# A change to a kernel

A Trainium2 kernel in Tile. Each change is traced through the code before it is run; then its result is given, and at the end why.

## The inputs

From the reference program:

~~~python
kernel_name = 'mk_xattn_seq_d2_seqx_r2_b4c051'
~~~

The reference program's inputs, by name, type and shape:

~~~text
x: float32 [4, 1024, 512]
ctx_1024: float32 [4, 64, 512]
L0_xattn_Wq_s: float32 [16, 512, 32]
L0_xattn_bq_s: float32 [16, 32]
L0_xattn_Wk_s: float32 [16, 512, 32]
L0_xattn_bk_s: float32 [16, 32]
L0_xattn_Wv_s: float32 [16, 512, 32]
L0_xattn_bv_s: float32 [16, 32]
L0_xattn_W1: float32 [512, 512]
L0_xattn_b1: float32 [512]
L0_xattn_g1: float32 [512]
L0_xattn_be1: float32 [512]
L0_xattn_Wq_c: float32 [16, 512, 32]
L0_xattn_bq_c: float32 [16, 32]
L0_xattn_Wk_c: float32 [16, 512, 32]
L0_xattn_bk_c: float32 [16, 32]
L0_xattn_Wv_c: float32 [16, 512, 32]
L0_xattn_bv_c: float32 [16, 32]
L0_xattn_W2: float32 [512, 512]
L0_xattn_b2: float32 [512]
L0_xattn_g2: float32 [512]
L0_xattn_be2: float32 [512]
L0_xattn_g3: float32 [512]
L0_xattn_be3: float32 [512]
L0_xattn_Wf1: float32 [512, 2048]
L0_xattn_bf1: float32 [2048]
L0_xattn_Wf2: float32 [2048, 512]
L0_xattn_bf2: float32 [512]
L1_xattn_Wt: float32 [512, 512]
L1_xattn_bt: float32 [512]
L1_xattn_Wv: float32 [512, 512]
L1_xattn_bv: float32 [512]
L1_xattn_Wg: float32 [512, 1024]
L1_xattn_bg: float32 [512]
L1_xattn_gamma: float32 [512]
L1_xattn_beta: float32 [512]
~~~

## The kernel

This version passes the check below. Parts that the changes do not touch are left out, as marked.

~~~python
import math
from contextlib import ExitStack
import concourse.bass as bass
import concourse.tile as tile
from concourse import mybir
from concourse._compat import with_exitstack
from concourse.masks import make_identity
F32 = mybir.dt.float32
FR = mybir.dt.float32r
AF = mybir.ActivationFunctionType
ALU = mybir.AluOpType
AX = mybir.AxisListType
PSUM = bass.MemoryType.PSUM
DRAM = bass.MemoryType.DRAM
P = 128
B, T, C, H = 4, 1024, 512, 16
DH = C // H
S = 64
FF = 4 * C
NC = C // P
NF = FF // P
TG = 512
NJ = TG // P
NG = T // TG
NT = T // P
HG = P // DH
EPS = 1e-5
QSCALE = math.sqrt(DH)
# ... lines 29 to 34 stand in the diff
ROWS = ["b1", "b2", "bv_c", "bf2", "gamma", "beta", "bg", "bv1"]
def raw(ap):
    return ap.bitcast(F32)
@with_exitstack
def decoder_then_fusion(ctx: ExitStack, tc: tile.TileContext, x, ctxT, cols, rows,
                        Wq_s, Wk_s, Wv_s, W1, Wq_c, Wk_c, Wv_c, W2, Wf1, Wf2,
                        Wt, WvT, WgT, out):
    nc = tc.nc
    const = ctx.enter_context(tc.tile_pool(name="const", reuse_waits="tile", bufs=1))
    small = ctx.enter_context(tc.tile_pool(name="small", reuse_waits="tile", bufs=8))
    dram = ctx.enter_context(tc.tile_pool(name="dram", bufs=1, space=DRAM))
    def chunks(w):
        return w.rearrange("(c p) n -> p c n", p=P)
    def load_row(pool, name, eng=None):
        i = ROWS.index(name)
        t = pool.tile([P, C], F32, tag=f"row_{name}", name=f"row_{name}")
        (eng or nc.scalar).dma_start(t, rows[i : i + 1, :].to_broadcast([P, C]))
        return t
    def split(hi, lo, src, uid, lo_eng=None):
        nc.scalar.copy(hi, src)
        (lo_eng or nc.vector).tensor_tensor(lo, src, hi, ALU.subtract)
    def split_biased(hi, lo, src, bias):
        nc.scalar.activation(hi, src, AF.Identity, bias=bias)
        nc.vector.scalar_tensor_tensor(lo, src, bias, hi, ALU.add, ALU.subtract)
    def load_split(pool, stage, w, name, sign=1.0, eng=None, tag="stage", width=C):
        k, n = w.shape[0] // P, w.shape[1]
        hi = pool.tile([P, k, n], FR, tag=f"{name}_hi", name=f"{name}_hi")
        lo = pool.tile([P, k, n], FR, tag=f"{name}_lo", name=f"{name}_lo")
        for c in range(k):
            for m in range(0, n, C):
                st = stage.tile([P, width], F32, tag=tag, name=f"st_{name}_{c}_{m}")[:, :C]
                (eng or nc.sync).dma_start(st, chunks(w)[:, c, m : m + C])
                at = slice(m, m + C)
                nc.scalar.activation(hi[:, c, at], st, AF.Copy, scale=sign)
                if sign == 1.0:
                    nc.vector.tensor_tensor(lo[:, c, at], st, hi[:, c, at], ALU.subtract)
                else:
                    nc.vector.scalar_tensor_tensor(lo[:, c, at], st, sign, hi[:, c, at],
                                                   ALU.mult, ALU.subtract)
        return hi, lo
    def products(ps, a, b, n_terms, a_at, b_at, extra=None):
        last = n_terms - 1
        for c in range(n_terms):
            for k, (i, j) in enumerate(((0, 0), (0, 1), (1, 0))):
                nc.tensor.matmul(ps, a_at(a[i], c), b_at(b[j], c), start=c == 0 and k == 0,
                                 stop=extra is None and c == last and k == 2)
        if extra is not None:
            nc.tensor.matmul(ps, extra[0], extra[1], start=False, stop=True)
    def product_steps(psum_of, a, b, a_at, b_at, width, end):
        held = {}
        def step(c):
            if c == 0:
                held["ps"] = psum_of()
            for k, (i, j) in enumerate(((0, 0), (0, 1), (1, 0))):
                nc.tensor.matmul(held["ps"], a_at(a()[i], c), b_at(b()[j], c),
# ... lines 90 to 96 stand in the diff
        streams = [s for s in streams if s]
        left = [sum(t for t, _ in s) or 1 for s in streams]
        total, at = list(left), [0] * len(streams)
        while any(i < len(s) for i, s in zip(at, streams)):
            k = min((k for k in range(len(streams)) if at[k] < len(streams[k])),
                    key=lambda k: (1 - left[k] / total[k]) / speed[k])
            t, f = streams[k][at[k]]
            if sooner[k]:
                with tc.high_priority(offset=sooner[k]):
                    f()
            else:
                f()
            left[k] -= t
            at[k] += 1
    ident = const.tile([P, P], F32, tag="ident", name="ident")
    make_identity(nc, ident)
    ident_r = const.tile([P, P], FR, tag="ident_r", name="ident_r")
# ... lines 114 to 119 left out
    for i, name in enumerate(("bq_s", "bq_c")):
        nc.vector.tensor_scalar(nbq[:, i * NC : (i + 1) * NC],
                                colv[:, COL_AT[name] : COL_AT[name] + NC], -1.0, None, ALU.mult)
    def col(name, c):
        at = COL_AT[name] + c
        return colv[:, at : at + 1]
    def moments(src, uid):
        stats = small.tile([P, nc.vector.BN_STATS_DIM], F32, tag="stats", name=f"stats_{uid}")
        nc.vector.bn_stats(stats, src)
# ... lines 129 to 134 left out
    def normalise(dst, src, uid):
        mean, rstd = moments(src, uid)
        nc.vector.tensor_scalar(dst, src, mean, rstd, ALU.subtract, ALU.mult)
    def normalised_T(parts, tiles, g, be, uid, new_psum):
        for c in range(NC):
            tp = new_psum(f"tpn_{uid}_{c}")
            for j, t in enumerate(tiles):
                nc.tensor.transpose(tp[:, j * P : (j + 1) * P], t[:, c * P : (c + 1) * P], ident)
            nc.scalar.activation(tp, tp, AF.Identity, bias=col(be, c), scale=col(g, c))
            split(parts[0][:, c, :], parts[1][:, c, :], tp, f"{uid}_{c}")
    groups = [(b, n) for b in range(B) for n in range(NG)]
    def dram_tiles(name, keys, shape):
        return {k: dram.tile(shape, F32, tag=f"{name}_{'_'.join(map(str, k))}",
                             name=f"{name}_{'_'.join(map(str, k))}") for k in keys}
    q_dram, k_dram = (dram_tiles(f"{w}d", [(b, n, g) for b, n in groups for g in range(NC)],
                                 [2 * DH, HG * TG]) for w in "qk")
    v_dram = dram_tiles("vd", [(b,) for b in range(B)], [P, NT, C])
    av_dram = dram_tiles("avd", [(b, n, g) for b, n in groups for g in range(NC)], [P, TG])
    den_dram = dram_tiles("dend", groups, [H, TG])
    inv_dram = dram_tiles("invd", groups, [H, TG])
    tiles_all = [(b, i) for b in range(B) for i in range(NT)]
# ... lines 156 to 158 left out
    side_dram = dram.tile([3, B, C], F32, tag="side_d", name="side_d")
    gate_bias_dram = dram.tile([1, C], F32, tag="gb_d", name="gb_d")
    agree0_dram = dram.tile([1, B], F32, tag="a0_d", name="a0_d")
    kc_dram = dram.tile([P, NC * B * S], F32, tag="kc_d", name="kc_d")
    vc_dram = dram.tile([B * S, C], F32, tag="vc_d", name="vc_d")
    def setup(psum, rows_pool, stage_pool):
# ... lines 165 to 170 left out
        def halve(pool, name, tag=None):
            parts = [pool.tile([P, NC, C], FR, tag=f"{tag or name}{k}", name=f"{name}{k}") for k in range(2)]
            for c in range(NC):
                split(parts[0][:, c], parts[1][:, c], held[name][:, c], f"{name}_{c}")
            held[name] = parts
        def halve_small(name, src):
            shape = [P, NC, src.shape[-1]]
            parts = [rows_pool.tile(shape, FR, tag=f"{name}{k}", name=f"{name}{k}") for k in range(2)]
            nc.vector.tensor_copy(parts[0], src)
            nc.vector.tensor_tensor(parts[1], src, parts[0], ALU.subtract)
            held[name] = parts
        def put(ps, m, bias, dst, uid):
# ... lines 183 to 187 left out
            nc.sync.dma_start(dst, out_row[:m])
        def across(a, m, w, bias, dst, uid):
            return product_steps(lambda: psum(f"psp_{uid}")[:m], lambda: held[a], lambda: held[w],
                                 lambda t, c: t[:, c, :], lambda t, c: t[:, c, :], C,
                                 lambda ps: put(ps, m, bias, dst, uid))
        def across_raw(a, m, w, bias, dst, uid):
            def step(c):
                if c == 0:
                    held["ps"] = psum(f"psp_{uid}")[:m]
                nc.tensor.matmul(held["ps"], held[a][:, c, :], held[w][:, c, :], start=c == 0, stop=c == NC - 1)
                if c == NC - 1:
                    put(held["ps"], m, bias, dst, uid)
            return [(4 * C, lambda c=c: step(c)) for c in range(NC)]
        def matrix(pool):
            def loads():
                load("wt", Wt)
                load("wgt", WgT[:C])
                row("bg")
                row("bv1")
                row("bv_c")
                bt = rows_pool.tile([P, NC, 1], F32, tag="bt", name="bt")
                nc.vector.tensor_copy(bt.rearrange("p c n -> p (c n)"), colv[:, COL_AT["bt"] : COL_AT["bt"] + NC])
                halve_small("bt", bt)
# ... lines 211 to 215 left out
            def merged(ps, o):
                parts = [rows_pool.tile([P, C], FR, tag=f"wm{k}", name=f"wm{k}_{o}") for k in range(2)]
                split(parts[0], parts[1], ps, f"wm_{o}")
                for k in range(2):
                    nc.sync.dma_start(wm_dram[:, k, o], raw(parts[k]))
            steps = [(0, loads), (0, split_loads)]
            for o in range(NC):
                steps += product_steps(lambda o=o: psum(f"pm_{o}"), lambda: held["wt"], lambda: held["wgt"],
                                       lambda w, c, o=o: w[:, c, o * P : (o + 1) * P],
                                       lambda w, c: w[:, c, :], C, lambda ps, o=o: merged(ps, o))
            return steps + across("bt", 1, "wgt", "bg", gate_bias_dram, "b")
        def context(pool):
            def load_context():
                held["kcT"] = pool.tile([P, NC, B * S], F32, tag="kcT", name="kcT_a")
                held["ct"] = [pool.tile([P, NC, B * S], FR, tag=f"ct{k}", name=f"ct{k}") for k in range(2)]
                held["pooled"] = rows_pool.tile([P, NC, B], F32, tag="pooled", name="pooled")
                for c in range(NC):
                    st = rows_pool.tile([P, C], F32, tag="side", name=f"st_ct_{c}", bufs=2)[:, : B * S]
                    nc.scalar.dma_start(st, ctxT[c * P : (c + 1) * P, :])
                    split(held["ct"][0][:, c], held["ct"][1][:, c], st, f"ct_{c}")
                    nc.vector.tensor_reduce(held["pooled"][:, c], st.rearrange("p (b s) -> p b s", s=S),
                                            AX.X, ALU.add)
                nc.vector.tensor_scalar(held["pooled"], held["pooled"], 1.0 / S, None, ALU.mult)
            def weight(name, w):
                parts = [pool.tile([P, NC, C], FR, tag=f"w{k}", name=f"{name}{k}") for k in range(2)]
                for c in range(NC):
                    st = rows_pool.tile([P, C], F32, tag="side", name=f"st_{name}_{c}", bufs=2)
                    nc.scalar.dma_start(st, chunks(w)[:, c])
                    split(parts[0][:, c], parts[1][:, c], st, f"{name}_{c}")
                held[name] = parts
            def keys(ps, g):
# ... lines 247 to 249 left out
            steps = [(0, load_context), (0, lambda: weight("wkc", Wk_c))]
            for g in range(NC):
                steps += product_steps(
                    lambda g=g: psum(f"pkc_{g}")[:, : B * S], lambda: held["wkc"], lambda: held["ct"],
                    lambda w, c, g=g: w[:, c, g * P : (g + 1) * P], lambda t, c: t[:, c, :], B * S,
                    lambda ps, g=g: keys(ps, g))
            steps.append((0, lambda: weight("wvc", Wv_c)))
            for i in range(B * S // P):
                steps += product_steps(
# ... lines 259 to 261 left out
            return steps
        def vision():
            def project():
                ps = psum("pvp")
                for o in range(NC):
                    for c in range(NC):
                        nc.tensor.matmul(ps[:, o * B : (o + 1) * B], held["wvT"][:, c, o * P : (o + 1) * P],
                                         held["pooled"][:, c, :], start=c == 0, stop=c == NC - 1)
                vpT = rows_pool.tile([P, NC, B], F32, tag="vpT", name="vpT")
                for o in range(NC):
                    nc.vector.tensor_scalar(vpT[:, o, :], ps[:, o * B : (o + 1) * B], col("bv1", o), None,
                                            ALU.add)
                held["vpT"] = vpT
            def constant():
                ps = psum("pag0")
                for c in range(NC):
                    nc.tensor.matmul(ps[:1, :B], col("bt", c), held["vpT"][:, c, :], start=c == 0,
                                     stop=c == NC - 1)
                agree0 = rows_pool.tile([1, B], F32, tag="agree0", name="agree0")
                nc.vector.tensor_copy(agree0, ps[:1, :B])
                nc.sync.dma_start(agree0_dram, agree0)
            steps = [(16, project)] + across_raw("pooled", B, "wvT", "bv1", side_dram[0], "v")
            steps.append((0, lambda: load("wt", Wt)))
            steps += across_raw("vpT", B, "wgv", None, side_dram[1], "g") + [(16, constant)]
            return steps + across_raw("vpT", B, "wt", None, side_dram[2], "a")
        return matrix, context, vision
    def self_attention(ph):
        QST, KST = 3, 4
        STACK_ORDER = ["qs2", "ks0", "ks1", "qs0", "qs1", "ks2", "ks3"]
        stacks = {}
        for w in STACK_ORDER:
            stk = ph.enter_context(tc.tile_pool(name=f"stk_{w}", reuse_waits="tile", bufs=1))
# ... lines 294 to 304 stand in the diff
        xp = fronts_of.enter_context(tc.tile_pool(name="xp_a", reuse_waits="tile", bufs=4))
# ... lines 306 to 312 stand in the diff
                                fill=MASKED, base=0, pattern=[[-1, P]], channel_multiplier=1)
        reach = cst.tile([P, P], F32, tag="reach", name="reach")
        nc.gpsimd.memset(reach, -FAR)
        nc.gpsimd.affine_select(out=reach, in_=reach, compare_op=ALU.is_ge, fill=FAR, base=0,
                                pattern=[[1, P]], channel_multiplier=-1)
        ones = cst.tile([P, DH], F32, tag="ones", name="ones")
        nc.gpsimd.memset(ones, 1.0)
        KS, KM = 3 * DH, 3 * DH + 2
        q_stacks = [stacks[f"qs{i}"] for i in range(QST)]
        k_stacks = [stacks[f"ks{i}"] for i in range(KST)]
# ... lines 323 to 330 stand in the diff
            hs = []
            def load(j):
                i = n * NJ + j
                t = xp.tile([P, C], F32, tag="x", name=f"x_{b}_{i}")
                nc.sync.dma_start(t, x[b, i * P : (i + 1) * P, :])
                normalise(t, t, f"{uid}_{j}")
                hs.append(t)
            def turn():
                parts = [xnp.tile([P, NC, TG], FR, tag=f"xn{n}_{k}", name=f"xn{k}_{uid}") for k in range(2)]
# ... lines 340 to 345 stand in the diff
            t = wp.tile([P, 2, NC, w], FR, tag=f"w{w}", name=f"w{which}_{i}", bufs=None if w == P else 1)
            if (which, i) in slices:
                nc.sync.dma_start(raw(t), slices[which, i])
                return t
            src, sign = sources[which]
            st = ptp.tile([P, 2, TG], F32, tag="pT", name=f"st_{which}_{i}")
            st = st.rearrange("p a b -> p (a b)")[:, : NC * w].rearrange("p (c n) -> p c n", c=NC)
            nc.sync.dma_start(st, chunks(src)[:, :, i * w : (i + 1) * w])
            nc.scalar.activation(t[:, 0], st, AF.Copy, scale=sign)
            nc.vector.scalar_tensor_tensor(t[:, 1], st, sign, t[:, 0], ALU.mult, ALU.subtract)
            slices[which, i] = dram.tile([P, 2, NC, w], F32, tag=f"w{which}{i}", name=f"w{which}{i}")
            nc.sync.dma_start(slices[which, i], raw(t))
            return t
        ws = {}
        def values(b, n, half):
            def load():
                if n == 0:
                    ws["v"] = weight_slice("v", half, C // 2)
            def end(ps, j):
                v = outp.tile([P, C // 2], F32, tag="vout", name=f"vout_{b}_{n}_{half}_{j}")
                nc.scalar.copy(v, ps)
                nc.sync.dma_start(v_dram[b,][:, n * NJ + j, half * (C // 2) : (half + 1) * (C // 2)], v)
            steps = [(0, load)]
            for j in range(NJ):
                steps += product_steps(
                    lambda j=j: psum(f"pv_{b}_{n}_{half}_{j}")[:, : C // 2],
                    lambda: xn[b, n], lambda: [ws["v"][:, 0], ws["v"][:, 1]],
                    lambda a, c, j=j: a[:, c, j * P : (j + 1) * P], lambda w, c: w[:, c, :], C // 2,
                    lambda ps, j=j: end(ps, j))
            return steps
        def project(b, n, g):
            steps = []
            for which, to in (("k", k_dram), ("q", q_dram)):
                def load(which=which):
                    if n == 0:
                        ws[which, g] = weight_slice(which, g, P)
                def end(ps, which=which, to=to):
                    parts = [qkp.tile([P, TG], FR, tag=f"part{k}", name=f"{which}{k}_{b}_{n}_{g}")
# ... lines 384 to 406 stand in the diff
                    slot = k_held.index(key)
                else:
                    slot = next(i for i in order if k_held[i] not in used)
                    k_held[slot] = key
                    stack, src = raw(k_stacks[slot]), k_dram[b, m, g]
                    flat = stack.rearrange("p r t -> p (r t)")
                    nc.sync.dma_start(flat[DH : 3 * DH], src)
                    nc.sync.dma_start(flat[:DH], src[:DH])
# ... lines 415 to 440 stand in the diff
                    nc.vector.tensor_reduce(dst, sc, AX.X, ALU.min)
# ... lines 442 to 459 stand in the diff
            for k in range(2):
# ... lines 461 to 482 stand in the diff
                    k = min(m, 2)
                    at = (r + i) % 2
# ... lines 485 to 563 stand in the diff
                pieces.append(matrix(late_pool("matrix")))
            elif u == first_late + 1:
                close_late()
                pieces.append(context(late_pool("context")))
# ... lines 568 to 578 stand in the diff
            close_late()
    def cross_attention(ph):
        def pool(name, bufs=1, **kw):
            return ph.enter_context(tc.tile_pool(name=f"{name}_x", bufs=bufs, reuse_waits="tile", **kw))
        w1p, rowp, hp, wqp, xnp, wts = pool("w1"), pool("row"), pool("hp", 4), pool("wq"), pool("xn"), pool("wts")
        sap, avp, xp = pool("sa", side="right"), pool("av", 2, side="right"), pool("xp", 12, side="right")
        ps_mm = ph.enter_context(tc.tile_pool(name="ps_mm_x", reuse_waits="tile", bufs=3, space=PSUM))
        ps_tp = ph.enter_context(tc.tile_pool(name="ps_tp_x", reuse_waits="tile", bufs=1, space=PSUM))
        ps_av = ph.enter_context(tc.tile_pool(name="ps_av_x", reuse_waits="tile", bufs=2, space=PSUM))
        ps_sc = ph.enter_context(tc.tile_pool(name="ps_sc_x", reuse_waits="tile", bufs=2, space=PSUM))
        def psum(name):
            return ps_mm.tile([P, TG], F32, tag="mm", name=name)
        w1 = load_split(w1p, xp, W1, "w1", tag="x")
        b1, b2 = load_row(rowp, "b1"), load_row(wts, "b2")
        big = ph.enter_context(tc.tile_pool(name="big_x", reuse_waits="tile", bufs=1))
        ptp = ph.enter_context(tc.tile_pool(name="pt_x", reuse_waits="tile", bufs=3))
        def parts_of(name, uid, bufs=1):
            pool = {"qT": big, "sa": sap, "xn": xnp}[name]
            return [pool.tile([P, NC, TG], FR, tag=f"{name}{k}", name=f"{name}{k}_{uid}", bufs=bufs)
                    for k in range(2)]
        sas, state = {}, {}
        def self_parts(b, n):
            uid = f"x{b}_{n}"
            flat = "h (a t) -> (h a) t"
            def invert():
                dens = small.tile([P, H * TG // P], F32, tag="dens", name=f"dens_{uid}", bufs=2)
                nc.sync.dma_start(dens, den_dram[b, n].rearrange(flat, t=H * TG // P))
                nc.vector.reciprocal(dens, dens)
                nc.sync.dma_start(inv_dram[b, n].rearrange(flat, t=H * TG // P), dens)
                sas[b, n] = parts_of("sa", uid)
            def divide(g):
                inv = avp.tile([P, TG], F32, tag="inv", name=f"inv_{uid}_{g}")
                src = inv_dram[b, n].rearrange("(g r) t -> g r t", r=HG)
                for r in range(HG):
                    nc.sync.dma_start(inv[r * DH : (r + 1) * DH],
                                      src[g, r : r + 1].to_broadcast([DH, TG]))
                av = avp.tile([P, TG], F32, tag="sav", name=f"sav_{uid}_{g}")
                nc.sync.dma_start(av, av_dram[b, n, g])
                nc.gpsimd.tensor_tensor(av, av, inv, ALU.mult)
                sa = sas[b, n]
                split_biased(sa[0][:, g, :], sa[1][:, g, :], av, col("bv_s", g))
            return [(0, invert)] + [(1, lambda g=g: divide(g)) for g in range(NC)]
        def self_end(b, n):
            uid = f"x{b}_{n}"
            xs, hs, held = [], [], {}
            def load(j):
# ... lines 625 to 628 left out
                xs.append(t)
            def added(ps, j):
# ... lines 631 to 635 left out
                hs.append(h)
            def turn(c):
# ... lines 638 to 641 left out
                tp = psum(f"tpn_{uid}_{c}")
                for j, t in enumerate(hs):
                    nc.tensor.transpose(tp[:, j * P : (j + 1) * P], t[:, c * P : (c + 1) * P], ident)
                nc.scalar.activation(tp, tp, AF.Identity, bias=col("be2", c), scale=col("g2", c))
                split(xn[0][:, c, :], xn[1][:, c, :], tp, f"{uid}_{c}")
# ... lines 647 to 649 left out
            loads = [(0, lambda j=j: load(j)) for j in range(NJ)]
# ... lines 651 to 663 left out
            return self_parts(b, n) + loads, adds, turns, queries
        def cross(b, n):
            xs, qT = state[b, n]
            keys = kbd[b % 2]
            HH = H // 2
            held = {}
            def spread_keys():
                for r in range(HG):
                    at = slice(r * DH, (r + 1) * DH)
                    block = [t[at, :, r * S : (r + 1) * S] for t in keys]
                    nc.vector.tensor_copy(block[0], kcT[at, :, b, :])
                    nc.vector.tensor_tensor(block[1], kcT[at, :, b, :], block[0], ALU.subtract)
            def scores(j, half):
                uid = f"c{b}_{n * NJ + j}_{half}"
                sc = ps_sc.tile([P, HH, S], F32, tag="sc", name=f"sc_{uid}")
                flat = sc.rearrange("p h s -> p (h s)")
                for k in range(2):
                    g = half * 2 + k
                    products(flat[:, k * HG * S : (k + 1) * HG * S], qT, keys, 1,
                             lambda t, c: t[:, g, j * P : (j + 1) * P], lambda t, c: t[:, g, :])
                top = small.tile([P, HH], F32, tag="topc", name=f"top_{uid}", bufs=2)
                nc.vector.tensor_reduce(top, sc, AX.X, ALU.min)
                pr = ptp.tile([P, HH, S], F32, tag="p", name=f"p_{uid}")
                den = small.tile([P, HH], F32, tag="denc", name=f"den_{uid}", bufs=2)
                if half:
                    nc.vector.tensor_scalar(top, top, QSCALE, None, ALU.mult)
                    for h in range(HH):
                        nc.scalar.activation(pr[:, h], sc[:, h], AF.Exp, scale=-QSCALE,
                                             bias=top[:, h : h + 1], accum_out=den[:, h : h + 1])
                else:
                    nc.vector.tensor_tensor(pr, sc, top.unsqueeze(2).to_broadcast([P, HH, S]), ALU.subtract)
                    nc.scalar.activation(pr, pr, AF.Exp, scale=-QSCALE)
                    nc.vector.tensor_reduce(den, pr, AX.X, ALU.add)
                inv = small.tile([P, HH], F32, tag="invc", name=f"inv_{uid}", bufs=2)
                nc.vector.reciprocal(inv, den)
                nc.gpsimd.tensor_tensor(pr, pr, inv.unsqueeze(2).to_broadcast([P, HH, S]), ALU.mult)
                held[j, half] = pr
            def turn(j, half):
                uid = f"c{b}_{n * NJ + j}_{half}"
                pr = held.pop((j, half)).rearrange("p h s -> p (h s)")
                tp = ps_tp.tile([P, TG], F32, tag="tp", name=f"tpp_{uid}")
# ... lines 705 to 709 left out
            def weigh(j, half):
                uid = f"c{b}_{n * NJ + j}_{half}"
                if half == 0:
                    held["av", j] = ps_av.tile([P, TG], F32, tag="av", name=f"av_{uid}")
                av, pT = held["av", j], held["pT", j, half]
# ... lines 715 to 719 left out
                if half:
                    ca = [ptp.tile([P, NC, P], FR, tag=f"ca{k}", name=f"ca{k}_{uid}", bufs=2)
                          for k in range(2)]
                    flat = [t.rearrange("p c q -> p (c q)") for t in ca]
# ... lines 724 to 730 left out
                return product_steps(lambda: ps_av.tile([P, C], F32, tag="av", name=f"po_c{b}_{n * NJ + j}"),
                                     lambda: held["ca", j], lambda: w2,
                                     lambda a, c: a[:, c, :], lambda w, c: w[:, c, :], C,
                                     lambda ps: added(ps, j))
            steps = [(0, spread_keys)] if n == 0 else []
# ... lines 736 to 753 left out
        for b in range(B):
            for k in range(2):
                src = vc_dram[b * S : (b + 1) * S, :].rearrange("s (n r d) -> s n r d", r=2, d=DH)
# ... lines 757 to 766 left out
        for k, at in enumerate(groups):
# ... lines 768 to 773 left out
    def feed_forward(ph):
        def pool(name, bufs=1, **kw):
            return ph.enter_context(tc.tile_pool(name=f"{name}_f", bufs=bufs, reuse_waits="tile", **kw))
# ... lines 777 to 792 left out
        def weight(which, f):
# ... lines 794 to 800 left out
            st = gz.tile([P, C], F32, tag="g", name=f"st_wf{which}_{f}")
            eng = nc.scalar if which == 1 else nc.sync
# ... lines 803 to 810 left out
            else:
                slices[which, f] = dram.tile([P, 2, C], F32, tag=f"wf{which}d{f}", name=f"wf{which}d{f}")
                nc.sync.dma_start(slices[which, f], raw(t))
            return t
        def front(b, n):
# ... lines 816 to 822 left out
            def turn(c):
# ... lines 824 to 827 left out
                tp = psum_tp(f"tpn_{uid}_{c}")
# ... lines 829 to 839 left out
        def spare(kept, name):
# ... lines 841 to 843 left out
        def feed(b, n, xn, turns):
# ... lines 845 to 855 left out
            def hidden(ps, f):
                h = t512.tile([P, TG], F32, tag="hT", name=f"hT_{uid}_{f}")
                nc.scalar.activation(h, ps, AF.Relu, bias=col("bf1", f))
                parts = [t512.tile([P, TG], FR, tag=f"hs{i}", name=f"hs{i}_{uid}_{f}") for i in range(2)]
# ... lines 860 to 862 left out
            def first(f):
# ... lines 864 to 870 left out
            def second(f):
                def step(j):
                    if f == 0:
                        acc.append(ps_acc.tile([P, C], F32, tag="acc", name=f"acc_{uid}_{j}"))
                    for m, (i0, i1) in enumerate(((0, 0), (0, 1), (1, 0))):
                        nc.tensor.matmul(acc[j], held[f][i0][:, j * P : (j + 1) * P], w[2, f][:, i1],
                                         start=f == 0 and m == 0, stop=f == NF - 1 and m == 2)
                    if f == NF - 1:
                        end(j)
# ... lines 880 to 889 left out
            steps = [(0, begin)]
# ... lines 891 to 898 left out
        def gates(b, n):
            steps = []
            for j in range(NJ):
                i, held = n * NJ + j, {}
                uid = f"o{b}_{i}"
                def turn(i=i, held=held, uid=uid):
                    tp = bank("mm" if i in kept_tiles(b) else "tp", f"tp_{uid}")
# ... lines 906 to 969 left out
        loads, turns, xn = front(*groups[0])
        run(loads + turns)
        loads, turns, xn_next = front(*groups[1])
# ... lines 973 to 1009 left out
_OUT = (B, T, C)
def kernel(**inputs):
# ... lines 1012 to 1034 left out
    args = [nc.dram_tensor(k, v.shape, mybir.dt.from_np(v.dtype), kind="ExternalInput").ap()
            for k, v in arrays.items()]
    args.append(nc.dram_tensor("out_0", _OUT, F32, kind="ExternalOutput").ap())
# ... lines 1038 to 1041 left out
~~~

## The check

Each version is built for the chip and then run in the instruction-level simulator with its race detector on. The run must end, and the outputs must be finite and agree with the reference within bounds. A version can fail by a data race, a semaphore race, a deadlock, NaN or inf, wrong values, a read of memory that it has not written, or a refusal by the build. The simulator fills memory that was never written with NaN and refuses most reads of bytes that still belong to an earlier tile. Tile gives a tile its slot at its first write; tiles of one tag take their slots in the order in which the code first writes them, while other ready work may be reordered; a deadlock over slots is found when the kernel is built. The race detector takes semaphore waits and drains, with what follows from them, as order. Queue order serves between TensorE's matmuls and transposes, except in the row-tile case below; on another engine it does not order a compute instruction's write after an earlier compute instruction's read, whatever the distance. It also counts as data races, when nothing orders them, two engines on one PSUM bank and 32-partition quadrant, reads included; two matmuls from different row tiles of one tiling mode into one bank and quadrant; and two Pool instructions in which different Q7 cores both read or both write the same 16 partitions, the cores being counted from each operand's start partition. A wait on an engine's compute instruction covers its earlier compute instructions. Most reads of SBUF or PSUM bytes last written under another tensor's name are refused, padding included.

## Change 1, to the kernel above

~~~diff
--- before.py
+++ after.py
@@ -29,6 +29,7 @@
 MASKED = 1e38
 FAR = 1e37
 TOP = 3e38
+Z = {'s': 4, 'f': 0, 'st': 3, 'av': 1, 'tpm': 's', 'den': 'st', 'main': 1.0, 'ahead0': 1.3, 'ahead1': 1.3, 'phi0': 10, 'phi1': 10, 'dv': [], 'tpl': 6, 'fill': 1.0, 'so0': 0, 'so1': 0, 'so2': 0, 'den_at': -2, 'o3': [0, 3, 1, 2], 'o9': [0, 7, 1, 6, 2, 5, 4, 3], 'o5': [0, 5, 1, 4, 2, 3], 'o7': [0, 2, 1, 3, 7, 4, 5, 6], 'val': {(0, 1): (1, 0), (1, 1): (0, 1), (2, 1): (1, 1)}, 'lat': [0.5, 0.8, 0.5, 0], 'pt': 4, 'per': 1, 'den_add': 'p', 'dve': 1}
 COLS = ["bq_s", "bk_s", "bv_s", "g1", "be1", "g2", "be2", "bq_c", "bk_c", "g3", "be3", "bt", "bv1", "bf1"]
 COL_AT = {name: NC * i for i, name in enumerate(COLS)}
 NCOLS = NC * (len(COLS) - 1) + NF
@@ -90,7 +91,11 @@
                                  start=c == 0 and k == 0, stop=c == NC - 1 and k == 2)
             if c == NC - 1:
                 end(held["ps"])
-        return [(3 * width, lambda c=c: step(c)) for c in range(NC)]
+        per = Z["per"]
+        def steps(c):
+            for i in range(c, c + per):
+                step(i)
+        return [(3 * width * per, lambda c=c: steps(c)) for c in range(0, NC, per)]
     def run(*streams, speed=None, sooner=None):
         speed = [v for v, s in zip(speed or [1.0] * len(streams), streams) if s]
         sooner = [v for v, s in zip(sooner or [0] * len(streams), streams) if s]
@@ -294,11 +299,13 @@
             stacks[w] = stk.tile([P, HG, TG], FR, tag=w, name=w)
         cst = ph.enter_context(tc.tile_pool(name="cst_a", reuse_waits="tile", bufs=1))
         outp = ph.enter_context(tc.tile_pool(name="out_a", reuse_waits="tile", bufs=2))
-        vp = ph.enter_context(tc.tile_pool(name="v_a", reuse_waits="tile", bufs=3))
-        ptp = ph.enter_context(tc.tile_pool(name="pt_a", reuse_waits="tile", bufs=4))
-        ps_s = ph.enter_context(tc.tile_pool(name="ps_s", reuse_waits="tile", bufs=4, space=PSUM))
-        ps_st = ph.enter_context(tc.tile_pool(name="ps_st", reuse_waits="tile", bufs=3, space=PSUM))
-        ps_av = ph.enter_context(tc.tile_pool(name="ps_av", reuse_waits="tile", bufs=1, space=PSUM))
+        vp = ph.enter_context(tc.tile_pool(name="v_a", reuse_waits="tile", bufs=2))
+        ptp = ph.enter_context(tc.tile_pool(name="pt_a", reuse_waits="tile", bufs=Z["pt"]))
+        ps_s = ph.enter_context(tc.tile_pool(name="ps_s", reuse_waits="tile", bufs=Z["s"], space=PSUM))
+        ps_st = ph.enter_context(tc.tile_pool(name="ps_st", reuse_waits="tile", bufs=Z["st"], space=PSUM)) if Z["st"] else None
+        ps_av = ph.enter_context(tc.tile_pool(name="ps_av", reuse_waits="tile", bufs=Z["av"], space=PSUM))
+        ps_f = ph.enter_context(tc.tile_pool(name="ps_f", reuse_waits="tile", bufs=Z["f"], space=PSUM)) if Z["f"] else None
+        ps_of = {"s": (ps_s, "s"), "st": (ps_st, "st") if ps_st else (ps_s, "s"), "f": (ps_f, "f"), "av": (ps_av, "av")}
         fronts_of = ExitStack()
         ph.push(fronts_of)
         wp = fronts_of.enter_context(tc.tile_pool(name="w_a", reuse_waits="tile", bufs=4))
@@ -306,7 +313,7 @@
         xnp = fronts_of.enter_context(tc.tile_pool(name="xn_a", reuse_waits="tile", bufs=1))
         qkp = fronts_of.enter_context(tc.tile_pool(name="qk_a", reuse_waits="tile", bufs=2))
         def psum(name):
-            return ps_s.tile([P, TG], F32, tag="s", name=name)
+            return (ps_f or ps_s).tile([P, TG], F32, tag="f" if ps_f else "s", name=name)
         mask = cst.tile([P, TG], F32, tag="mask", name="mask")
         nc.gpsimd.memset(mask, 0.0)
         nc.gpsimd.affine_select(out=mask[:, TG - P :], in_=mask[:, TG - P :], compare_op=ALU.is_ge,
@@ -323,8 +330,8 @@
         def ones_rows():
             for t in k_stacks:
                 nc.gpsimd.memset(raw(t[KS:KM]), 1.0)
-        AHEAD = 3
-        LATENCY = [0.8, 1.2, 0.0]
+        AHEAD = 4
+        LATENCY = Z["lat"]
         xn = {}
         def front(b, n):
             uid = f"s{b}_{n}"
@@ -340,6 +347,14 @@
                 normalised_T(parts, hs, "g1", "be1", uid, psum)
                 xn[b, n] = parts
             return [(0, lambda j=j: load(j)) for j in range(NJ)], [(4 * TG, turn)]
+        def tiles_of(b, g):
+            return [(0, 1, 2, 3), (4, 5, 6, 7)] if (b, g) == (0, 0) else [(0, 1, 6, 7), (2, 3, 4, 5)]
+        def columns(tiles, n):
+            at = [j for j, tile in enumerate(tiles) if tile // NJ == n]
+            if not at:
+                return None
+            first = tiles[at[0]] % NJ
+            return slice(at[0] * P, (at[-1] + 1) * P), slice(first * P, (first + len(at)) * P)
         sources = {"k": (Wk_s, 1.0), "q": (Wq_s, -1.0), "v": (Wv_s, 1.0)}
         slices = {}
         def weight_slice(which, i, w):
@@ -384,23 +399,27 @@
                              for k in range(2)]
                     bias = col("bk_s", g) if which == "k" else nbq[:, g : g + 1]
                     split_biased(parts[0], parts[1], ps, bias)
-                    for k in range(2):
-                        dst = to[b, n, g][k * DH : (k + 1) * DH].rearrange("d (r t) -> r d t", t=TG)
-                        nc.sync.dma_start(dst, raw(parts[k]))
+                    moves = [(to[b, n, g], slice(0, TG), slice(0, TG))] if which == "k" else [
+                        (to[b, h, g], *shared) for h, tiles in enumerate(tiles_of(b, g))
+                        if (shared := columns(tiles, n))]
+                    for dram_tile, at, src in moves:
+                        for k in range(2):
+                            dst = dram_tile[k * DH : (k + 1) * DH].rearrange("d (r t) -> r d t", t=TG)
+                            nc.sync.dma_start(dst[:, :, at], raw(parts[k])[:, src])
                 steps.append((0, load))
                 steps += product_steps(
                     lambda which=which: psum(f"p{which}_{b}_{n}_{g}"),
                     lambda which=which: [ws[which, g][:, 0], ws[which, g][:, 1]], lambda: xn[b, n],
                     lambda a, c: a[:, c, :], lambda a, c: a[:, c, :], TG, end)
             return steps
-        units = [(b, g, n) for b in range(B) for g in range(NC) for n in range(NG)]
+        units = [(b, g, h, tiles) for b in range(B) for g in range(NC) for h, tiles in enumerate(tiles_of(b, g))]
         order = list(range(KST))
-        k_at, k_held, q_at, v_at = {}, [None] * KST, {}, {}
+        k_at, k_held, q_at, v_at, v_held = {}, [None] * KST, {}, {}, set()
         def keys_of(u):
-            b, g, n = units[u]
-            return [(b, g, m) for m in range(n + 1)]
+            b, g, _, tiles = units[u]
+            return [(b, g, m) for m in range(tiles[-1] // NJ + 1)]
         def load_stacks(u, since):
-            b, g, n = units[u]
+            b, g, h, _ = units[u]
             used = {k for w in range(since, u + 1) for k in keys_of(w)}
             for m, key in enumerate(keys_of(u)):
                 if key in k_held:
@@ -415,26 +434,32 @@
                 order.remove(slot)
                 order.append(slot)
                 k_at[u, m] = k_stacks[slot]
-            v_at[u] = vp.tile([P, NT, P], F32, tag="v", name=f"v_{u}")
-            keys = (n + 1) * NJ
-            nc.sync.dma_start(v_at[u][:, :keys], v_dram[b,][:, :keys, g * P : (g + 1) * P])
+            if (b, g) not in v_at:
+                v_at[b, g] = vp.tile([P, NT, P], F32, tag="v", name=f"v_{b}_{g}")
+            new = [key[2] for key in keys_of(u) if key not in v_held]
+            v_held.update(keys_of(u))
+            if new:
+                kbs = slice(new[0] * NJ, (new[-1] + 1) * NJ)
+                nc.sync.dma_start(v_at[b, g][:, kbs], v_dram[b,][:, kbs, g * P : (g + 1) * P])
             q_at[u] = q_stacks[u % len(q_stacks)]
             flat = raw(q_at[u]).rearrange("p r t -> p (r t)")
-            nc.sync.dma_start(flat[: 2 * DH], q_dram[b, n, g])
-            nc.sync.dma_start(flat[2 * DH : 3 * DH], q_dram[b, n, g][:DH])
+            nc.sync.dma_start(flat[: 2 * DH], q_dram[b, h, g])
+            nc.sync.dma_start(flat[2 * DH : 3 * DH], q_dram[b, h, g][:DH])
         def maxima(u):
-            b, g, n = units[u]
+            tiles = units[u][3]
             held = {}
             def begin():
                 held["top"] = small.tile([P, NG, HG * NJ], F32, tag="top", name=f"top_{u}", bufs=2)
+            def width(tile, m):
+                return min(TG, (tile + 1) * P - m * TG)
             def scores(r, j, m):
-                w = (j + 1) * P if m == n else TG
+                w = width(tiles[j], m)
                 sc = ps_s.tile([P, TG], F32, tag="s", name=f"s_{u}_{r}_{j}_{m}")
                 nc.tensor.matmul(sc[:, :w], q_at[u][:KS, r, j * P : (j + 1) * P],
                                  k_at[u, m][:KS, r, :w], start=True, stop=True)
                 at = r * NJ + j
                 dst = held["top"][:, m, at : at + 1]
-                if m == n:
+                if m == tiles[j] // NJ:
                     nc.vector.tensor_tensor_reduce(sc[:, :w], sc[:, :w], mask[:, TG - w :],
                                                    1.0, TOP, ALU.add, ALU.min, dst)
                 else:
@@ -442,18 +467,20 @@
             steps = [(0, begin)]
             for r in range(HG):
                 for j in range(NJ):
-                    steps += [((j + 1) * P if m == n else TG, lambda r=r, j=j, m=m: scores(r, j, m))
-                              for m in range(n + 1)]
+                    steps += [(width(tiles[j], m), lambda r=r, j=j, m=m: scores(r, j, m))
+                              for m in range(tiles[j] // NJ + 1)]
             return steps + [(0, lambda: put_maxima(u, held["top"]))]
         def put_maxima(u, top):
-            n, qs = units[u][2], q_at[u]
+            tiles, qs = units[u][3], q_at[u]
             least = top[:, 0]
-            if n:
-                nc.vector.tensor_tensor(least, least, top[:, 1], ALU.min)
+            far = [j for j, tile in enumerate(tiles) if tile >= NJ]
+            if far:
+                a, c = (t.rearrange("p (r j) -> p r j", j=NJ)[:, :, far[0] :] for t in (least, top[:, 1]))
+                nc.vector.tensor_tensor(a, a, c, ALU.min)
             parts = small.tile([P, 2, HG * NJ], FR, tag="mp", name=f"mp_{u}", bufs=2)
             nc.vector.tensor_scalar(parts[:, 0], least, -1.0, None, ALU.mult)
             nc.vector.scalar_tensor_tensor(parts[:, 1], least, -1.0, parts[:, 0], ALU.mult, ALU.subtract)
-            tp = ps_s.tile([2 * HG * NJ, P], FR, tag="s", name=f"tpm_{u}")
+            tp = ps_of[Z["tpm"]][0].tile([2 * HG * NJ, P], FR, tag=ps_of[Z["tpm"]][1], name=f"tpm_{u}")
             nc.tensor.transpose(tp, parts.rearrange("p k m -> p (k m)"), ident_r)
             mT = small.tile([2 * HG * NJ, P], FR, tag="mT", name=f"mT_{u}", bufs=2)
             nc.vector.tensor_copy(mT, tp)
@@ -461,22 +488,23 @@
                 nc.sync.dma_start(raw(qs[KS + k : KS + k + 1].rearrange("p r (j q) -> p (r j) q", q=P)),
                                   raw(mT[k * HG * NJ : (k + 1) * HG * NJ, :]))
         def attend(u):
-            b, g, n = units[u]
-            order = [0,7,1,6,2,5,4,3] if n else [0,3,1,2]
+            b, g, h, tiles = units[u]
+            order = Z["o%d" % tiles[-1]] if tiles[0] != 4 else Z["o9"]
+            first_col = [P * sum(tile < kb for tile in tiles) for kb in range(tiles[-1] + 1)]
             last = order[-1]
             held = {}
             def exps(kb, r, m):
-                c0 = max(0, (kb - n * NJ) * P)
+                c0 = first_col[kb]
                 w = TG - c0
                 if r == 0:
                     tag, bufs = ("total", 4) if kb == order[0] else ("pT", None)
                     held[kb] = [ptp.tile([P, 2, TG], F32, tag=tag, name=f"pT_{u}_{kb}_{i}", bufs=bufs)
                                 for i in range(2)]
-                st = ps_st.tile([P, m, w], F32, tag="st", name=f"st_{u}_{kb}_{r}")
+                st = ps_of["st"][0].tile([P, m, w], F32, tag=ps_of["st"][1], name=f"st_{u}_{kb}_{r}")
                 for i in range(m):
                     nc.tensor.matmul(st[:, i], k_at[u, kb // NJ][:KM, r + i, (kb % NJ) * P : (kb % NJ + 1) * P],
                                      q_at[u][:KM, r + i, c0:], start=True, stop=True)
-                if kb >= n * NJ:
+                if kb in tiles:
                     nc.vector.tensor_tensor(st[:, :, :P], st[:, :, :P],
                                             reach.unsqueeze(1).to_broadcast([P, m, P]), ALU.max)
                 for i in range(0, m, 2):
@@ -485,79 +513,91 @@
                     nc.scalar.activation(held[kb][(r + i) // 2][:, at : at + k, c0:], st[:, i : i + k], AF.Exp,
                                          scale=-QSCALE)
             def weigh(kb):
-                c0 = max(0, (kb - n * NJ) * P)
+                c0 = first_col[kb]
                 if kb == order[0]:
                     held["av"] = ps_av.tile([P, TG], F32, tag="av", name=f"av_{u}")
                 for r in range(HG):
                     nc.tensor.matmul(held["av"][r * DH : (r + 1) * DH, c0:],
-                                     v_at[u][:, kb, r * DH : (r + 1) * DH],
+                                     v_at[b, g][:, kb, r * DH : (r + 1) * DH],
                                      held[kb][r // 2][:, r % 2, c0:], start=kb == order[0], stop=kb == last)
                 if kb != order[0]:
-                    spare = u + AHEAD - len(units)
+                    spare = u + 3 - len(units)
                     for i, (t, p) in enumerate(zip(held[0], held[kb])):
-                        eng = nc.vector if i and spare >= 0 and (kb % 2 or spare > 1) else nc.gpsimd
+                        eng = nc.vector if i and (spare >= 0 and (kb % 2 or spare > 1) or spare < 0 and kb in Z["dv"]) else nc.gpsimd
                         eng.tensor_tensor(t[:, :, c0:], t[:, :, c0:], p[:, :, c0:], ALU.add)
                 if kb == last:
                     avs = outp.tile([P, TG], F32, tag="avs", name=f"avs_{u}", bufs=1)
                     nc.scalar.copy(avs, held["av"])
-                    nc.sync.dma_start(av_dram[b, n, g], avs)
+                    for n in range(NG):
+                        if shared := columns(tiles, n):
+                            nc.sync.dma_start(av_dram[b, n, g][:, shared[1]], avs[:, shared[0]])
             def sums():
-                den = ps_st.tile([P, TG], F32, tag="st", name=f"den_{u}")
+                den = ps_of[Z["den"]][0].tile([P, TG], F32, tag=ps_of[Z["den"]][1], name=f"den_{u}")
                 for r in range(HG):
                     nc.tensor.matmul(den[r * DH : (r + 1) * DH, :], ones, held[0][r // 2][:, r % 2, :],
                                      start=True, stop=True)
                 dens = outp.tile([P, TG], F32, tag="dens", name=f"dens_{u}", bufs=1)
                 nc.scalar.copy(dens, den)
-                nc.sync.dma_start(den_dram[b, n][g * HG : (g + 1) * HG, :], dens[::DH, :])
+                for n in range(NG):
+                    if shared := columns(tiles, n):
+                        nc.sync.dma_start(den_dram[b, n][g * HG : (g + 1) * HG, shared[1]], dens[::DH, shared[0]])
             steps = []
             for i, kb in enumerate(order + [None]):
                 if kb is not None:
-                    w = TG - max(0, (kb - n * NJ) * P)
+                    w = TG - first_col[kb]
                     m = TG // w if w <= TG // 2 else 1
                     steps += [(m * w, lambda kb=kb, r=r, m=m: exps(kb, r, m)) for r in range(0, HG, m)]
                 if i:
                     kb = order[i - 1]
-                    w = TG - max(0, (kb - n * NJ) * P)
+                    w = TG - first_col[kb]
                     steps.append((4 * w, lambda kb=kb: weigh(kb)))
             return steps, [(5 * TG, sums)]
         pieces = []
         fronts = {at: front(*at) for at in groups}
-        for b, g, n in units:
+        for b, g, n in [(b, g, n) for b in range(B) for g in range(NC) for n in range(NG)]:
             piece = project(b, n, g)
-            if (g, n) == (0, 0) and b == 0:
-                piece = fronts[b, 0][0] + [(0, ones_rows)] + fronts[b, 0][1] + fronts[b, 1][0] + piece
             if (g, n) == (0, 0):
-                piece = fronts[b, 1][1] + piece if b else piece + fronts[b, 1][1] + values(b, 0, 0)
-            if (g, n) == (0, 1):
-                piece = piece + values(b, 1, 0)
-            elif (g, n) == (1, 1):
-                piece = piece + values(b, 0, 1)
-            elif (g, n) == (2, 1):
-                piece = piece + values(b, 1, 1)
+                piece = (fronts[b, 1][1] + piece if b else
+                         fronts[b, 0][0] + [(0, ones_rows)] + fronts[b, 0][1] + fronts[b, 1][0] + piece
+                         + fronts[b, 1][1] + values(b, 0, 0))
+            elif (g, n) in Z["val"]:
+                piece = piece + values(b, *Z["val"][g, n])
             if b + 1 < B:
                 if (g, n) == (2, 1):
                     piece = piece + fronts[b + 1, 0][0]
+                elif (g, n) == (3, 0):
+                    piece = piece + fronts[b + 1, 0][1]
                 elif (g, n) == (3, 1):
-                    piece = fronts[b + 1, 0][1] + piece + values(b + 1, 0, 0) + fronts[b + 1, 1][0]
+                    piece = piece + values(b + 1, 0, 0) + fronts[b + 1, 1][0]
             pieces.append(piece)
         def loads(u, since):
             return [(0, lambda: load_stacks(u, since))]
         run(pieces[0])
         load_stacks(0, 0)
         run(maxima(0), pieces[1] + loads(1, 0))
-        pieces[AHEAD] = pieces[2] + loads(2, 0) + pieces[AHEAD]
+        pieces[AHEAD] = pieces[2] + pieces[3] + loads(2, 0) + pieces[AHEAD]
         late = []
         def late_pool(name):
             late.append(tc.tile_pool(name=name, bufs=1, reuse_waits="tile"))
             return late[-1].__enter__()
         def close_late():
             late.pop().__exit__(None, None, None)
+        begun = []
         before, first_late = [], len(units) - AHEAD
         for u in range(len(units)):
             if u and u + 2 < len(units):
                 load_stacks(u + 2, u)
             main, after = attend(u)
-            ahead = maxima(u + 1) if u + 1 < len(units) else []
+            n = u % 2
+            ahead, begun = begun, []
+            if not ahead and u + 1 < len(units):
+                ahead = maxima(u + 1)
+            if u and u + 2 < len(units) and Z["phi%d" % n]:
+                begun = maxima(u + 2)
+                k = Z["phi%d" % n]
+                first = begun[: k]
+                first.insert(Z["tpl"], ahead.pop())
+                ahead, begun = ahead + first, begun[k:]
             if u == first_late:
                 fronts_of.close()
                 matrix, context, vision = setup(psum, late_pool("rows_a"), late_pool("stage_a"))
@@ -568,11 +608,13 @@
             elif u == first_late + 2:
                 close_late()
                 pieces.append(vision())
+            else:
+                pieces.append([])
             fill = pieces[u + AHEAD]
-            if u >= first_late:
+            if u >= first_late and fill:
                 lead = next(i for i, (t, _) in enumerate(fill) if t)
                 fill.insert(lead, (LATENCY[u - first_late] * sum(t for t, _ in fill), lambda: None))
-            run(main[: 3 * HG + 2] + before + main[3 * HG + 2 :], ahead, fill, speed=(1.0, 1.2 if u else 2, 1.0), sooner=(20, 20, 0))
+            run(main[: 3 * HG + Z["den_at"]] + before + main[3 * HG + Z["den_at"] :], ahead, fill, speed=(Z["main"], Z["ahead%d" % n] if u else 2, Z["fill"]), sooner=(Z["so0"], Z["so1"], Z["so2"]))
             before = after
         run(before)
         while late:
~~~

### Trace

Step 1. Hunks in order.
- Z: a table of constants. 's': 4, 'f': 0, 'st': 3, 'av': 1 keeps PSUM at 4+3+1 = 8 banks, as before.
- `product_steps`: groups of `per` = 1, so the same steps.
- Pools: `v_a` goes from 3 to 2 slots; `ps_f` is None; `psum` still uses tag "s".
- AHEAD goes from 3 to 4; LATENCY gets four entries.
- `tiles_of`, `columns`: a unit is now four query tiles, possibly from both halves.
- `project.end`: q columns are scattered into `q_dram[b, h, g]`.
- `units`, `keys_of`, `load_stacks`: V tile per (b, g), each half loaded once; `v_held`.
- `maxima`, `put_maxima`, `attend`: widths, masks and output columns per tile.
- Driver: pieces re-timed, `begun` carries part of `maxima(u+2)`, new `run` arguments.

Step 2. Are q columns placed right? For (0,1,6,7) and n=0, `at` = [0,1], first = 0, so the slices are (0:256, 0:256). For n=1, `at` = [2,3], first = 6%4 = 2, giving (256:512, 256:512). For (2,3,4,5): n=0 gives (0:256, 256:512); n=1 gives first 0, (256:512, 0:256). For (0,1,2,3) with n=1 the result is None and is filtered. Each q tile is filled in 512 columns. In `dst[:, :, at]` the view is "d r t", and `raw(parts[k])[:, src]` is [128, 256] against [32, 4, 256]. The old code paired [128, 512] with [32, 4, 512] the same way: equal element count and order (partition = d*4+r). The slice keeps that order, since `"d (r t) -> r d t"` gives [r, d, t], matched with partition r*32+d. The destination is in DRAM, so its dims are free.

Step 3. Is q in DRAM written before it is read? For (0,0), unit 0 is tiles 0..3, needing only project(0,0,0) = pieces[0]; `run(pieces[0])` precedes `load_stacks(0, 0)`. Unit 1 is (4..7), needing project(0,1,0) = pieces[1], and `loads(1, 0)` is appended after it. Unit 2 = (0,1,0,(0,1,6,7)) needs pieces[2] and pieces[3], both placed before `loads(2, 0)` in pieces[4]. Values: unit 0 reads v half 0, columns g*128 with g=0, blocks 0..3, from `values(b, 0, 0)` in pieces[0]. Unit 1 needs `values(0,1,0)`: 'val' (0,1): (1,0) in pieces[1], before loads(1). Good. `load_stacks(0,0)` reads `k_dram[0,0,0]`, written in pieces[0].

Step 4. Main loop order. At u=0 fill is pieces[4] = old [2]+[3]+loads(2)+project(0,0,2). At u=1: `load_stacks(3, 1)`; unit 3 is (0,1,h=1), needing pieces 2 and 3: done. At u=1 fill is pieces[5] = project(0,1,2) with (2,1): (1,1). At u=2: `load_stacks(4, 2)`, unit 4 is (b0, g2, h0), needing projects 4 and 5: done at u=0 and 1. It needs V half 1 (g=2, columns 256..383): `values(b,0,1)` at (1,1) = pieces[3], `values(b,1,1)` at (2,1) = pieces[5]: both done. In general unit u+2 with even u needs piece u+3, filled at loop u-1. Unit u+2 with odd u needs piece u+2. Both hold. Next batch: unit 8 (b=1, g=0) is loaded at u=6 and needs pieces 8 and 9, filled at 4 and 5. V of b=1: `values(1,0,0)` is in piece 7 at (3,1), `values(1,1,0)` in piece 9 at (0,1). Both traced before u=6.

Step 5. xn slots. Is `xn0` of b+1 overwritten too early? Tag f"xn{n}_{k}" with one buffer. `fronts[b+1,0][1]` (turn) comes at the end of piece (3,0), after `project(b,0,3)`. Later readers of xn[b,0]: `values(b,0,1)` at (1,1), earlier. Piece (3,1) projects from xn[b,1]. `values(b+1,0,0)` reads xn[b+1,0] afterwards. xn[b+1,1] turns at the start of piece (0,0) of b+1, after `project(b,1,3)`. The x tiles: four slots; the loads of (b+1,0) in piece (2,1), turn in (3,0), then the loads of (b+1,1) in (3,1): order is safe. Piece [0]: loads of (0,1) come after turn (0,0). Good. `ws["v"]` is one name: halves appear in order (0,0) half 0, (0,1) half 0, (1,1) half 1 n=0, (2,1) half 1 n=1. `values(b,0,1)` sets half 1 when n==0. Then (3,1) sets half 0 for b+1. Consistent. `ws[which, g]` tag w128 has 4 slots: k and q of g, reused at n=1; k,q of g+1 are loaded after. Safe in either case.

Step 6. K stack slots. KST = 4. `used` for load_stacks(u+2, since u) covers keys of u..u+2. For u=1: unit 1 keys (0,0,0),(0,0,1); unit 2 (tiles[-1]=7): both of g=1; unit 3 (tiles[-1]=5): both of g=1. Four slots. At u=2: units 2, 3 are g=1, unit 4 is g=2: four keys. `since` for `loads(2, 0)`: units 0,1 (g=0) and 2 (g=1): four. `next(...)` always finds one. Odd u: units u (g), u+1, u+2 (g+1): four. Good. k_at is set only when a key misses?

The line `k_at[u, m] = k_stacks[slot]` follows the if/else and `order.remove(slot)`, so it is set for both.

Step 7. V tile. 'v' with 2 slots, one per (b, g). v for g+2 gets its slot after g's readers; at load for unit u+2 (g+1 new, traced at even u) the tile is the one before g's slot. At u=2 (g=1 attending), v[2] takes the slot of v[0], last read by attend(1), already traced. At the u=0 fill, v[1] takes the free slot. Fine. Does any old-slot tile get a partial write? For unit 0, new = [0], blocks 0:4; unit 1 keys are m=0,1; new = [1], kbs = 4:8, a write into the same tile, disjoint columns. Others load 0:8. For (2..5) nothing new. attend reads kb up to tiles[-1]. Good.

Step 8. Q stacks: QST 3, u%3. load_stacks(u+2) writes the stack of u-1, whose attend is traced. But `before` (sums) reads only held[0], not q. `begun` = maxima(u+2) is traced at u; it reads q_at[u+2], loaded at u's start. At u=0 no `load_stacks(2)` except in fill, and `if u and` guards begun. Good.

Step 9. maxima split. `maxima(u)` gives [begin] + scores + [put]. `begun[:10]` holds begin and nine scores. `first.insert(6, ahead.pop())` pops put_maxima(u+1) and places it after six items of first. Is put(u+1) before attend(u+1)? Yes: put(u+1) ends in run(u), and attend(u+1) is traced in the next run. Then the next loop has ahead = the remainder of maxima(u+2), ending in its put. If at u=1: ahead = maxima(2) whole; begun = maxima(3). At u+2 == len: begun empty; ahead = prior begun. At u=30: begun = [] and ahead is the remainder of maxima(31). At 31 both are empty. "top" has 2 slots: top(u+2) begins before put(u+1) is traced, while top(u+1) is held: two alive, two slots. Then top(u+3) begins after top(u+1) is put. Good.

Step 10. Widths. `scores` runs m in range(tiles[j]//4 + 1). For tile 6: m=0 width 512; m=1 width min(512, 7*128-512=384). Its mask applies on m == 1. `mask[:, TG - w:]` masks the last 128 columns: the diagonal block 6. Right. For tile 1, m=0: width 256. k_at[u, m] exists up to tiles[-1]//4.

Step 11. put_maxima. far for (0,1,6,7) = [2,3], a = least[:, r, 2:4] min top[:,1]. Columns of top[:,1] for j=0,1 are not written and not read. For (4..7) far[0]=0. For (0..3) far is empty. Good. The transpose stays on tag "s".

Step 12. attend first columns. (0,1,6,7): kb=0: 0; kb=1: 128; kb=2..6: 256; kb=7: 384. Is `kb in tiles` diagonal at c0? kb=6: first_col = 256, tile 6 sits at 256. Yes. kb=2..5 are full for tiles 6, 7. (2,3,4,5): kb 0,1,2: 0; 3: 128; 4: 256; 5: 384. (4..7): kb 0..4: 0; 5: 128, 6: 256, 7: 384. `order`: tiles[-1]=7 gives "o7", 3 gives "o3", 5 gives "o5"; (4..7) gives "o9". All permutations: o7 = [0,2,1,3,7,4,5,6], eight; o5 six. The first is kb=0 with full width, so start covers all columns.

Step 13. PSUM accumulation. `stop=kb == last` on a partial column range: o7's last is 6, columns 256:512; the PSUM page says `last_mm` acts as 0x0. Columns 0:256 then end without a stop flag. In the old code o3's last was 2 (columns 256:) and o9's last was 3, full only for that order; o3 already ended partial. No read guard is shown that depends on it, and the has_written bits stay set.

Step 14. exps shapes. w=256: m=2, st [P,2,256], one bank. w=128: m=4. w=384: m=1. For m=4 the loop `range(0, m, 2)` writes k=2 blocks into both held tiles. `pT` slots: Z["pt"] = 4, two tiles per kb, so exps(kb) and weigh(previous) overlap at two kb. Same as before. 'total' 4: the first kb's pair for two units, needed until `sums`, which is `before` in the next run at position `3*HG - 2` = 10.

Step 15. Can that position misorder slots? main for o7: kb=0 gives four steps (w=512), kb=2 (w=256, m=2) two steps, weigh(0), kb=1 (w=384) four, weigh(2), and so on; the insertion at 10 lies before weigh(2). Sums(u-1) uses tag "st" from three slots, no dependency on later items. total(u+1) waits on sums(u-1), traced before. 'av': one slot; the av of u is first written at weigh(0), index 6, after av(u-1) is copied in run(u-1). For unit 0, o3 has the sums list empty. `outp` dens has one slot and its DMAs read it; Tile orders that.

Step 16. Adds. `spare = u+3-len(units)`; Z["dv"] is []; engine choice vector or gpsimd with held tiles in SBUF, both legal. Tile carries the dependencies. The add targets `held[0]`, order[0] = 0. Good. Columns c0: of p are the ones written; unwritten columns of p are not read.

Step 17. Outputs. av_dram[b, n, g] columns get shared[1]: units h=0 and 1 together cover 0:512 of both n. den the same, `dens[::DH, shared[0]]` is [4, 256] to [4, 256] for units with tiles from both halves.

Step 18. The tail. len(units) = 32, first_late = 28. pieces: 32 before; at u=28 index 32 is matrix, 29 context, 30 vision, 31 appends [] and `fill = pieces[35]`. But the `else` also covers u < 28: does it append there? The chain is `if u == first_late / elif +1 / elif +2 / else`, so the else runs for u = 0..27 too, appending [] each time. Then pieces has 32+28 = 60 entries by u=28, and matrix lands at index 60.

Step 19. Consequence: at u=28 `fill = pieces[32]` is [], an entry appended at u=0. u=29, 30, 31 read pieces[33..35], also []. `if u >= first_late and fill:` skips quietly. So the matrix, context and vision steps never run. Does the hidden chain differ? The hunk leaves out only lines after `close_late()`; the printed order shows `if u == first_late:` directly after the ahead block, then `matrix(late_pool("matrix"))` appended, `elif u == first_late + 1`, and `elif u == first_late + 2` with the new else. The chain has no guard for u below first_late.Step 20. Who then writes the constants? `kc_dram` and `vc_dram` come from `context`'s ends; `side_dram`, `gate_bias_dram`, `agree0_dram` and `wm_dram` come from `across`, `vision` and `merged`. All of those are closures inside the lists that are never passed to `run`. `cross_attention` reads `vc_dram[b * S : (b + 1) * S, :]` and kcT, so it reads DRAM tiles that nothing wrote. The load of kcT itself is in left-out lines; the vc_dram read is printed.

Step 21. Does anything fail sooner? The calls `matrix(...)`, `context(...)`, `vision()` only build lists, since `load_context` and `weight` are lambdas; the empty pools close without tiles. `run` with an empty fill filters it through `streams = [s for s in streams if s]`, and `speed`/`sooner` are zipped before that. No earlier refusal appears.

Step 22. Weighing. The retimed attention traces clean. The `else: pieces.append([])` fires on every u below 28, so the setup work is appended past the indices that are ever consumed. On every schedule `vc_dram` is read without a write. The forecast is a read of never-written memory; NaN in the output is the second-best reading of the same fault.

Verdict before the run: it reads memory that it has not written, or goes out of bounds (chance of passing: 4 in 100).

### Result

The version produced NaN or inf.

~~~text
NonfiniteError: kc_d_261 has 131072 nan elements, 100%
~~~

## Trying a fix

Steps 18 to 20 found it: `kc_d_261` is `kc_dram`, and 131072 is its 128 × 1024 elements, none written because `context` never runs. The padding must come only after `vision()`, at `u` = 31, so its branch needs that condition; re-indexing `fill` would keep 28 stray entries.

~~~diff
--- before.py
+++ after.py
@@ -609,5 +609,5 @@
                 close_late()
                 pieces.append(vision())
-            else:
+            elif u > first_late + 2:
                 pieces.append([])
             fill = pieces[u + AHEAD]
~~~

With 32 pieces at `u` = 28, indices 32, 33 and 34 become matrix, context and vision, and 35 the empty list, which `fill` skips. `LATENCY` has entries for all of them. The setup work now runs for the first time here, one unit further from the end, in pools opened after `fronts_of.close()`; a space or slot fault there could have been hidden. `v_a` is one slot smaller, so space should be no tighter than before the change. Chance of passing: 88 in 100.

The patched version passed the check.

The pass confirms that the setup work runs once the padding waits for the end; the patched version was not run on a chip. The patch cures the fault and gives up no overlap and no part of the change. "The padding must come only after `vision()`" is too strong: a bound on the index at `fill = pieces[u + AHEAD]`, with no padding at all, would mend it there. No run tested the retimed hunks one by one.

## Why change 1 failed

The rule is plain list order: `append` places an entry at the current length, so a producer is consumed only if the length at that trip equals an index that is read then or at a later trip. Before the change the chain had no `else`, and AHEAD was 3, so matrix went to index 32 and was read at u = 29. A chip would be harmed too: the code emits no instruction that computes these keys, so cross-attention would use whatever DRAM held (not run).

The trace in hindsight. Step 18 decided the case by noticing that the `else` covers u below 28. It opens with "at u=28 index 32 is matrix", which is false, as its own later sentences correct. Step 2 misstates a view: `"d (r t) -> r d t"` gives [4, 32, t] with partition r·32 + d, not [32, 4, t] with partition d·4 + r; its own later sentence has the right order, and its conclusion stands. Step 19 says that the hunk leaves out only lines after `close_late()`; the lines between the two hunks are the four from `pieces.append(matrix(late_pool("matrix")))` to `pieces.append(context(late_pool("context")))`, which the kernel prints, so its conclusion stands. Step 21 calls `load_context` and `weight` lambdas, but both are defs; the first is put in the list uncalled and the second is wrapped in a lambda, so its point stands. Step 22 ranked NaN second to a refused read; the message shows the unwritten DRAM reported as NaN, in `kc_d`, where step 20 had leaned on `vc_dram`. Step 20 left the `kcT` load to lines not printed, and step 21's claim that nothing fails sooner rests partly on left-out `setup` lines; the result bears it out. The patched version's pass shows that the retimed attention of steps 2 to 17 holds in the check.

To carry over. When a branch pads a list that a loop later reads by index, count its length at every trip, including the trips before the branch was meant to matter, and confirm that each appended entry lands at an index that is read. A guard that skips empty work can hide dropped producers.
